# A change to a kernel

A Trainium2 kernel in Tile for eight cores. Each change is traced through the code before it is run; then its result is given, and at the end why.

## The inputs

From the reference program:

~~~python
kernel_name = 'mk_xattn_ffn_d2_seqx_r4_08d087'
~~~

The reference program's inputs, by name, type and shape, before any split over the cores:

~~~text
x: bfloat16 [8, 112, 256]
ctx_512: bfloat16 [8, 375, 128]
L0_xattn_Wq: bfloat16 [256, 256]
L0_xattn_bq: bfloat16 [256]
L0_xattn_Wk: bfloat16 [128, 256]
L0_xattn_bk: bfloat16 [256]
L0_xattn_Wv: bfloat16 [128, 256]
L0_xattn_bv: bfloat16 [256]
L0_ffn_gate_W: bfloat16 [8, 256]
L0_ffn_W_gate: bfloat16 [8, 1024, 256]
L0_ffn_W_up: bfloat16 [8, 1024, 256]
L0_ffn_W_down: bfloat16 [8, 256, 1024]
L1_xattn_Wq: bfloat16 [256, 256]
L1_xattn_bq: bfloat16 [256]
L1_xattn_Wk: bfloat16 [128, 256]
L1_xattn_bk: bfloat16 [256]
L1_xattn_Wv: bfloat16 [128, 256]
L1_xattn_bv: bfloat16 [256]
L1_xattn_Wo: bfloat16 [256, 256]
L1_xattn_bo: bfloat16 [256]
L1_ffn_w1: bfloat16 [8, 1024, 256]
L1_ffn_w2: bfloat16 [8, 256, 512]
L1_ffn_router_w: bfloat16 [8, 256]
~~~

## The kernel

This version passes the check below. Lines that stand in the diff are not repeated here, as marked.

~~~python
import numpy as np
# ... lines 2 to 12 stand in the diff
KT = 125
def input_shard_spec():
    return {
        "x": (CORES, None, None),
        "ctx_512": (CORES, None, None),
        "L0_ffn_W_gate": (CORES, None, None),
        "L0_ffn_W_up": (CORES, None, None),
        "L0_ffn_W_down": (CORES, None, None),
        "L1_ffn_w1": (CORES, None, None),
# ... lines 22 to 29 stand in the diff
    return cst, bmk
def kernel(tc, ins, outs):
    nc = tc.nc
    out = outs[0]
# ... lines 34 to 334 stand in the diff
            ix = wk.tile([T, 8], DT.uint32, name="ix" + nm)
            V.max_index(out=ix[:], in_max=mx[:], in_values=vals)
            ixf = wk.tile([T, 2], F32, name="ixf" + nm)
            V.tensor_copy(ixf[:], ix[:, 0:2])
            return mx, ixf
        _, ixf = top2(pi[:], "0")
        wa = wk.tile([T, 8], F32, name="wa")
        V.tensor_scalar(wa[:], iota8[:T], ixf[:, 0:1], pi[:, 0:1], ALU.is_equal, ALU.mult)
        wb = wk.tile([T, 8], F32, name="wb")
# ... lines 344 to 449 stand in the diff
                for m in range(4):
                    for k in range(2):
# ... lines 452 to 471 stand in the diff
~~~

## The check

Each version is built for the chip and then run in the instruction-level simulator with its race detector on. The run must end, and the outputs must be finite and agree with the reference within bounds. A version can fail by a data race, a semaphore race, a deadlock, NaN or inf, wrong values, a read of memory that it has not written, or a refusal by the build. The simulator fills memory that was never written with NaN and refuses most reads of bytes that still belong to an earlier tile. Tile gives a tile its slot at its first write; tiles of one tag take their slots in the order in which the code first writes them, while other ready work may be reordered; a deadlock over slots is found when the kernel is built.

## Change 1, to the kernel above

~~~diff
--- before.py
+++ after.py
@@ -2,11 +2,12 @@
 import ml_dtypes
 import concourse.bass as bass
 from concourse import mybir
+from concourse.masks import make_identity
 DT = mybir.dt
 AX = mybir.AxisListType
 ALU = mybir.AluOpType
 AF = mybir.ActivationFunctionType
-BF, F32 = DT.bfloat16, DT.float32
+BF, F32, F32R = DT.bfloat16, DT.float32, DT.float32r
 CORES = ("core_a", "core_b", "hbm")
 GROUP = [list(range(8))]
 T, D, KV = 112, 256, 375
@@ -22,8 +23,8 @@
         "L1_ffn_w2": (CORES, None, None),
     }
 def _tables():
-    cst = np.concatenate([np.eye(128), np.tile(np.arange(8), (128, 1))], 1).astype(np.float32)
-    p = np.arange(64)
+    cst = np.tile(np.arange(8), (128, 1)).astype(np.float32)
+    p = np.arange(128)
     rep = (np.arange(8)[:, None] == (p // 8)[None, :]).astype(np.float32)
     big = 1e37 * (1.0 - np.eye(8))
     bmk = np.concatenate([rep, big], 1).astype(np.float32).astype(ml_dtypes.bfloat16)
@@ -34,301 +35,330 @@
     V, S, P, TE = nc.vector, nc.scalar, nc.gpsimd, nc.tensor
     cst_np, bmk_np = _tables()
     cst_d = nc.inline_tensor(cst_np, name="cst_tab")
-    idb_d = nc.inline_tensor(np.eye(128, dtype=np.float32).astype(ml_dtypes.bfloat16), name="idb_tab")
     bmk_d = nc.inline_tensor(bmk_np, name="bmk_tab")
+    ET = mybir.EngineType
     with (
         tc.tile_pool(name="w", bufs=1) as w,
         tc.tile_pool(name="work", bufs=2) as wk,
         tc.tile_pool(name="ps", bufs=6, space=bass.MemoryType.PSUM) as ps,
         tc.tile_pool(name="pss", bufs=2, space=bass.MemoryType.PSUM) as pss,
+        tc.manual_schedule(engines={ET.PE, ET.Activation, ET.DVE, ET.Pool, ET.SP}),
     ):
         def pt(shape, dtype=F32, name="pt"):
             return ps.tile(shape, dtype, name=name, tag="p")
         def pst(shape, dtype=F32, name="pst"):
             return pss.tile(shape, dtype, name=name, tag="s")
-        x0 = w.tile([T, D], BF, name="x0")
-        nc.sync.dma_start(out=x0[:], in_=ins["x"][0])
+        def load(shape, src, name):
+            t = w.tile(shape, BF, name=name)
+            nc.sync.dma_start(out=t[:], in_=src)
+            return t
+        brow = w.tile([1, 7, D], BF, name="brow")
+        bnames = ["L0_xattn_bq", "L0_xattn_bk", "L0_xattn_bv", "L1_xattn_bq", "L1_xattn_bk", "L1_xattn_bv", "L1_xattn_bo"]
+        def bload(i):
+            nc.sync.dma_start(out=brow[:, i, :], in_=ins[bnames[i]][:].unsqueeze(0))
+        x0 = load([T, D], ins["x"][0], "x0")
+        ctx = load([KT, 3, 128], ins["ctx_512"][0].rearrange("(k p) d -> p k d", p=KT), "ctx")
+        wk0 = load([128, D], ins["L0_xattn_Wk"][:, :], "wk0")
+        bload(1)
+        bload(0)
+        wq0 = load([128, 2, D], ins["L0_xattn_Wq"][:, :].rearrange("(k p) e -> p k e", p=128), "wq0")
+        wv0 = load([128, D], ins["L0_xattn_Wv"][:, :], "wv0")
+        bload(2)
+        gw = load([8, D], ins["L0_ffn_gate_W"][:, :], "gw")
+        wgn = load([128, 8, D], ins["L0_ffn_W_gate"][0].rearrange("(m p) d -> p m d", p=128), "wgn")
+        wun = load([128, 8, D], ins["L0_ffn_W_up"][0].rearrange("(m p) d -> p m d", p=128), "wun")
+        w1n = load([128, 8, D], ins["L1_ffn_w1"][0].rearrange("(m p) d -> p m d", p=128), "w1n")
+        w2n = load([128, 2, 512], ins["L1_ffn_w2"][0].rearrange("(k p) f -> p k f", p=128), "w2n")
+        wdn = load([128, 2, 1024], ins["L0_ffn_W_down"][0].rearrange("(k p) f -> p k f", p=128), "wdn")
+        bmk = load([8, 136], bmk_d[:, :], "bmk")
+        rw = load([8, D], ins["L1_ffn_router_w"][:, :], "rw")
+        wk1 = load([128, D], ins["L1_xattn_Wk"][:, :], "wk1")
+        wq1 = load([128, 2, D], ins["L1_xattn_Wq"][:, :].rearrange("(k p) e -> p k e", p=128), "wq1")
+        wv1 = load([128, D], ins["L1_xattn_Wv"][:, :], "wv1")
+        wo1 = load([128, 2, D], ins["L1_xattn_Wo"][:, :].rearrange("(k p) e -> p k e", p=128), "wo1")
+        iota8 = w.tile([128, 8], F32, name="iota8")
+        nc.sync.dma_start(out=iota8[:], in_=cst_d[:, :])
+        for i in (3, 4, 5, 6):
+            bload(i)
         idb = w.tile([128, 128], BF, name="idb")
-        nc.scalar.dma_start(out=idb[:], in_=idb_d[:, :])
-        ctx = w.tile([KT, 3, 128], BF, name="ctx")
-        nc.scalar.dma_start(out=ctx[:], in_=ins["ctx_512"][0].rearrange("(k p) d -> p k d", p=KT))
-        wq0 = w.tile([128, 2, D], BF, name="wq0")
-        nc.sync.dma_start(out=wq0[:], in_=ins["L0_xattn_Wq"][:, :].rearrange("(k p) e -> p k e", p=128))
-        wk0 = w.tile([128, D], BF, name="wk0")
-        nc.scalar.dma_start(out=wk0[:], in_=ins["L0_xattn_Wk"][:, :])
-        brow = w.tile([1, 7, D], BF, name="brow")
-        for i, n in enumerate(["L0_xattn_bq", "L0_xattn_bk", "L0_xattn_bv", "L1_xattn_bq", "L1_xattn_bk", "L1_xattn_bv", "L1_xattn_bo"]):
-            (nc.sync if i % 2 == 0 else nc.scalar).dma_start(out=brow[:, i, :], in_=ins[n][:].unsqueeze(0))
-        wv0 = w.tile([128, D], BF, name="wv0")
-        nc.sync.dma_start(out=wv0[:], in_=ins["L0_xattn_Wv"][:, :])
-        cst = w.tile([128, cst_np.shape[1]], F32, name="cst")
-        nc.scalar.dma_start(out=cst[:], in_=cst_d[:, :])
-        idf, iota8 = cst[:, 0:128], cst[:, 128:136]
-        gw = w.tile([8, D], BF, name="gw")
-        nc.sync.dma_start(out=gw[:], in_=ins["L0_ffn_gate_W"][:, :])
-        rw = w.tile([8, D], BF, name="rw")
-        nc.scalar.dma_start(out=rw[:], in_=ins["L1_ffn_router_w"][:, :])
-        wgn = w.tile([128, 8, D], BF, name="wgn")
-        nc.sync.dma_start(out=wgn[:], in_=ins["L0_ffn_W_gate"][0].rearrange("(m p) d -> p m d", p=128))
-        wun = w.tile([128, 8, D], BF, name="wun")
-        nc.scalar.dma_start(out=wun[:], in_=ins["L0_ffn_W_up"][0].rearrange("(m p) d -> p m d", p=128))
-        wdn = w.tile([128, 2, 1024], BF, name="wdn")
-        nc.sync.dma_start(out=wdn[:], in_=ins["L0_ffn_W_down"][0].rearrange("(k p) f -> p k f", p=128))
-        w1n = w.tile([128, 8, D], BF, name="w1n")
-        nc.scalar.dma_start(out=w1n[:], in_=ins["L1_ffn_w1"][0].rearrange("(m p) d -> p m d", p=128))
-        w2n = w.tile([128, 2, 512], BF, name="w2n")
-        nc.sync.dma_start(out=w2n[:], in_=ins["L1_ffn_w2"][0].rearrange("(k p) f -> p k f", p=128))
-        wq1 = w.tile([128, 2, D], BF, name="wq1")
-        nc.sync.dma_start(out=wq1[:], in_=ins["L1_xattn_Wq"][:, :].rearrange("(k p) e -> p k e", p=128))
-        wk1 = w.tile([128, D], BF, name="wk1")
-        nc.scalar.dma_start(out=wk1[:], in_=ins["L1_xattn_Wk"][:, :])
-        wv1 = w.tile([128, D], BF, name="wv1")
-        nc.scalar.dma_start(out=wv1[:], in_=ins["L1_xattn_Wv"][:, :])
-        wo1 = w.tile([128, 2, D], BF, name="wo1")
-        nc.sync.dma_start(out=wo1[:], in_=ins["L1_xattn_Wo"][:, :].rearrange("(k p) e -> p k e", p=128))
-        bmk = w.tile([8, 72], BF, name="bmk")
-        nc.sync.dma_start(out=bmk[:], in_=bmk_d[:, :])
+        make_identity(nc, idb[:])
+        idf = w.tile([128, 128], F32, name="idf")
+        make_identity(nc, idf[:])
         ones = w.tile([1, 512], BF, name="ones")
         V.memset(ones[:], 1.0)
-        S.preload_act_table_set("natural_log_exp_and_others")
+        S.preload_act_table_set("exp_and_others")
         lnk = w.tile([128, 1], F32, name="lnk")
         V.memset(lnk[:], -float(np.log(128.0)))
-        epst = w.tile([128, 1], F32, name="epst")
-        V.memset(epst[:], 1e-5)
-        def layernorm(xin, dst, nm):
+        mhalf = w.tile([128, 1], F32, name="mhalf")
+        V.memset(mhalf[:], -0.5)
+        ebase = w.tile([128, 8], F32, name="ebase")
+        V.memset(ebase[:], float(np.e))
+        def ln_stats(xin, nm):
             st = wk.tile([T, 6], F32, name="st_" + nm)
             V.bn_stats(out=st[:], in_=xin)
             mv = wk.tile([T, 2], F32, name="mv_" + nm)
             V.bn_aggr(out=mv[:], in_=st[:])
             rs = wk.tile([T, 1], F32, name="rs_" + nm)
-            S.activation(rs[:], mv[:, 1:2], AF.Ln, bias=epst[:T]); S.activation(rs[:], rs[:], AF.Exp, scale=-0.5)
+            P.scalar_tensor_tensor(rs[:], mv[:, 1:2], 1e-5, mhalf[:T], ALU.add, ALU.pow)
+            return mv, rs
+        def ln_apply(dst, xin, mv, rs):
             V.tensor_scalar(dst, xin, mv[:, 0:1], rs[:], ALU.subtract, ALU.mult)
-        def transpose_bf(src, n, nm):
-            t = pt([128, 2, n], BF, name="tp_" + nm)
+        def transpose2(src, n, ident, dtype, nm):
+            t = pt([128, 2, n], dtype, name="tp_" + nm)
             for k in range(2):
-                TE.transpose(t[:, k, :], src[:, k * 128:(k + 1) * 128], idb[:n, :n])
+                TE.transpose(t[:, k, :], src[:, k * 128:(k + 1) * 128], ident[:n, :n])
             return t
-        def evac(i, o, a):
-            if i % 2 == 0:
-                V.tensor_copy(o, a)
-            else:
-                S.copy(o, a)
-        ctxT = w.tile([128, KV], BF, name="ctxT")
+        def allgather(dst, src):
+            with tc.collective(replica_groups=GROUP, shared_outs=[dst], sems=1) as cc:
+                (r,) = cc.sems
+                n = cc.remote_dma_broadcast_einops(dst, src, remote_sem=r, repeat="R p f -> S p R f")
+                cc.wait_inc(r, n, acquire=[dst])
+        mv, rs = ln_stats(x0[:], "l0")
+        kps0 = [pt([128, KV], name="kp") for m in range(2)]
         cps = pt([128, 3, 128], BF, name="ctxps")
         for k in range(3):
             TE.transpose(cps[:, k, 0:KT], ctx[:, k, :], idb[:KT, :KT])
-        V.tensor_copy(ctxT[:].rearrange("p (k t) -> p k t", k=3), cps[:, :, 0:KT])
+        ctxT = w.tile([128, KV], BF, name="ctxT")
+        S.copy(ctxT[:].rearrange("p (k t) -> p k t", k=3), cps[:, :, 0:KT])
         xn = wk.tile([T, D], BF, name="xn")
-        layernorm(x0[:], xn[:], "l0")
-        xps = transpose_bf(xn, T, "xn0")
+        ln_apply(xn[:], x0[:], mv, rs)
+        for m in range(2):
+            TE.matmul(kps0[m][:], wk0[:, m * 128:(m + 1) * 128], ctxT[:], start=True, stop=False)
+        xps = transpose2(xn, T, idb, BF, "xn0")
         xnT = w.tile([128, 2, T], BF, name="xnT0")
         V.tensor_copy(xnT[:], xps[:])
-        qT = w.tile([128, 2, T], BF, name="qT0")
-        kT = w.tile([128, 2, KV], BF, name="kT0")
+        kT = w.tile([128, 2, KV], F32R, name="kT0")
         for m in range(2):
-            kp = pt([128, KV], name="kp")
-            TE.matmul(kp[:], wk0[:, m * 128:(m + 1) * 128], ctxT[:], start=True, stop=False)
-            TE.matmul(kp[:], brow[:, 1, m * 128:(m + 1) * 128], ones[:, 0:KV], start=False, stop=True)
-            S.copy(kT[:, m, :], kp[:])
+            TE.matmul(kps0[m][:], brow[:, 1, m * 128:(m + 1) * 128], ones[:, 0:KV], start=False, stop=True)
+            S.copy(kT[:, m, :], kps0[m][:])
         qp = pt([128, 2, T], name="qp")
         for m in range(2):
+            TE.matmul(qp[:, m, :], brow[:, 0, m * 128:(m + 1) * 128], ones[:, 0:T], start=True, stop=False)
             for k in range(2):
-                TE.matmul(qp[:, m, :], wq0[:, k, m * 128:(m + 1) * 128], xnT[:, k, :], start=(k == 0), stop=False)
-            TE.matmul(qp[:, m, :], brow[:, 0, m * 128:(m + 1) * 128], ones[:, 0:T], start=False, stop=True)
+                TE.matmul(qp[:, m, :], wq0[:, k, m * 128:(m + 1) * 128], xnT[:, k, :], start=False, stop=(k == 1))
+        qT = w.tile([128, 2, T], F32R, name="qT0")
         V.tensor_copy(qT[:], qp[:])
         sp = pt([T, KV], name="sp")
         for m in range(2):
             TE.matmul(sp[:], qT[:, m, :], kT[:, m, :], start=(m == 0), stop=(m == 1))
         nmx = wk.tile([T, 1], F32, name="nmx")
         V.tensor_reduce(nmx[:], sp[:], AX.X, ALU.max, negate=True)
-        pr = wk.tile([T, KV], BF, name="pr")
-        rsum = wk.tile([T, 1], F32, name="rsum")
-        S.activation(pr[:], sp[:], AF.Exp, bias=nmx[:], accum_out=rsum[:])
         v0 = w.tile([KT, 3, D], BF, name="v0")
+        vps = []
         for k in range(3):
             vp = pt([KT, D], name="vp")
             TE.matmul(vp[:], ctxT[:, k * KT:(k + 1) * KT], wv0[:], start=True, stop=False)
             TE.matmul(vp[:], ones[:, 0:KT], brow[:, 2, :], start=False, stop=True)
-            evac(k, v0[:, k, :], vp[:])
-        rrec = wk.tile([T, 1], F32, name="rrec")
-        V.reciprocal(rrec[:], rsum[:])
+            vps.append(vp)
+        pr = wk.tile([T, KV], BF, name="pr")
+        rsum = wk.tile([T, 1], F32, name="rsum")
+        S.activation(pr[:], sp[:], AF.Exp, bias=nmx[:], accum_out=rsum[:])
+        V.tensor_copy(v0[:, 0, :], vps[0][:])
+        V.tensor_copy(v0[:, 1, :], vps[1][:])
+        S.copy(v0[:, 2, :], vps[2][:])
         pps = pt([KT, 3, T], BF, name="pps")
         for k in range(3):
             TE.transpose(pps[:, k, :], pr[:, k * KT:(k + 1) * KT], idb[:T, :T])
         pT = wk.tile([KT, 3, T], BF, name="pT")
         V.tensor_copy(pT[:], pps[:])
+        rrec = wk.tile([T, 1], F32, name="rrec")
+        V.reciprocal(rrec[:], rsum[:])
         op = pt([T, D], name="op")
         for k in range(3):
             TE.matmul(op[:], pT[:, k, :], v0[:, k, :], start=(k == 0), stop=(k == 2))
         x1 = w.tile([T, D], F32, name="x1")
         V.scalar_tensor_tensor(x1[:], op[:], rrec[:], x0[:], ALU.mult, ALU.add)
-        def wT8(src, nm):
+        def tbank(eng, dst, pairs):
+            t = pt([128, 8, 128], BF, name="wtp")
+            for i, src in enumerate(pairs):
+                TE.transpose(t[:, i, :], src, idb[:])
+            (S.copy if eng is S else V.tensor_copy)(dst, t[:, 0:len(pairs), :])
+        wgT = w.tile([128, 8, 2, 128], BF, name="wgT")
+        wuT = w.tile([128, 8, 2, 128], BF, name="wuT")
+        wdT = w.tile([128, 8, D], BF, name="wdT")
+        w1s = [w.tile([128, 1024], BF, name=f"w1s{k}") for k in range(2)]
+        w2s = w.tile([128, 1024], BF, name="w2s")
+        def t_gu(eng, dst, src, hh):
+            tbank(eng, dst[:, 4 * hh:4 * hh + 4].rearrange("p m k f -> p (m k) f"),
+                  [src[:, 4 * hh + m, k * 128:(k + 1) * 128] for m in range(4) for k in range(2)])
+        def wT8(src, nm, scale):
             t = pt([128, 2, 8], BF, name="t8" + nm)
             for k in range(2):
                 TE.transpose(t[:, k, :], src[:, k * 128:(k + 1) * 128], idb[:8, :8])
             r = w.tile([128, 2, 8], F32, name="gT" + nm)
-            V.tensor_copy(r[:], t[:])
+            V.tensor_scalar(r[:], t[:], scale, None, ALU.mult)
             return r
-        gwT = wT8(gw, "g")
-        rwT = wT8(rw, "r")
-        def ln_router(xin, wt, nm):
-            xf = wk.tile([T, D], F32, name="xf" + nm)
-            layernorm(xin[:], xf[:], nm)
-            tp = pt([128, 2, T], F32, name="tpf" + nm)
-            for k in range(2):
-                TE.transpose(tp[:, k, :], xf[:, k * 128:(k + 1) * 128], idf[:T, :T])
-            xb = w.tile([128, 2, T], BF, name="xbT" + nm)
-            S.copy(xb[:], tp[:])
-            xt = wk.tile([128, 2, T], F32, name="xfT" + nm)
-            V.tensor_copy(xt[:], tp[:])
-            lg = pst([T, 8], name="lg" + nm)
-            for k in range(2):
-                TE.matmul(lg[:], xt[:, k, :], wt[:, k, :], start=(k == 0), stop=(k == 1))
-            return xb, lg
-        xb1, lg = ln_router(x1, gwT, "f0")
+        mv, rs = ln_stats(x1[:], "f0")
+        t_gu(S, wgT, wgn, 0)
+        gwT = wT8(gw, "g", -20.0)
+        xf = wk.tile([T, D], F32, name="xf")
+        ln_apply(xf[:], x1[:], mv, rs)
+        tp = transpose2(xf, T, idf, F32, "f0")
+        xt = wk.tile([128, 2, T], F32, name="xfT")
+        V.tensor_copy(xt[:], tp[:])
+        xb1 = w.tile([128, 2, T], BF, name="xbT1")
+        S.copy(xb1[:], tp[:])
+        lg = pst([T, 8], name="lg0")
+        for k in range(2):
+            TE.matmul(lg[:], xt[:, k, :], gwT[:, k, :], start=(k == 0), stop=(k == 1))
+        rmx = wk.tile([T, 1], F32, name="rmx")
+        V.tensor_reduce(rmx[:], lg[:], AX.X, ALU.max)
+        la = w.tile([T, 8], F32, name="la")
+        V.tensor_scalar(la[:], lg[:], rmx[:], None, ALU.subtract)
+        Lt = w.tile([T, 8, 8], F32, name="Lt")
         XT = w.tile([128, 8, 2 * T], BF, name="XT")
-        with tc.collective(replica_groups=GROUP, shared_outs=[XT[:]], sems=1) as cc:
-            (r,) = cc.sems
-            n = cc.remote_dma_broadcast_einops(XT[:], xb1[:].rearrange("p k t -> p (k t)"), remote_sem=r, repeat="R p f -> S p R f")
-            cc.wait_inc(r, n, acquire=[XT[:]])
-        mn = wk.tile([T, 1], F32, name="mn")
-        V.tensor_reduce(mn[:], lg[:], AX.X, ALU.min)
-        mn20 = wk.tile([T, 1], F32, name="mn20")
-        V.tensor_scalar(mn20[:], mn[:], 20.0, None, ALU.mult)
-        ex8 = wk.tile([T, 8], F32, name="ex8")
-        es8 = wk.tile([T, 1], F32, name="es8")
-        S.activation(ex8[:], lg[:], AF.Exp, bias=mn20[:], scale=-20.0, accum_out=es8[:])
-        lse = wk.tile([T, 1], F32, name="lse")
-        S.activation(lse[:], es8[:], AF.Ln)
-        off = wk.tile([T, 1], F32, name="off")
-        V.tensor_tensor(off[:], mn20[:], lse[:], ALU.subtract)
-        la = w.tile([T, 8], F32, name="la")
-        V.tensor_scalar(la[:], lg[:], -20.0, off[:], ALU.mult, ALU.add)
-        Lt = w.tile([T, 8, 8], F32, name="Lt")
-        with tc.collective(replica_groups=GROUP, shared_outs=[Lt[:]], sems=1) as cc:
-            (r,) = cc.sems
-            n = cc.remote_dma_broadcast_einops(Lt[:], la[:], remote_sem=r, repeat="R p f -> S p R f")
-            cc.wait_inc(r, n, acquire=[Lt[:]])
-        tctr = [0]
-        def tbank(dst, pairs):
-            t = pt([128, 8, 128], BF, name="wtp")
-            for i, src in enumerate(pairs):
-                TE.transpose(t[:, i, :], src, idb[:])
-            evac(tctr[0], dst, t[:, 0:len(pairs), :])
-            tctr[0] += 1
-        wgT = w.tile([128, 2, 1024], BF, name="wgT")
-        wuT = w.tile([128, 2, 1024], BF, name="wuT")
-        wdT = w.tile([128, 8, D], BF, name="wdT")
-        w1s = [w.tile([128, 1024], BF, name=f"w1s{k}") for k in range(2)]
-        w2s = w.tile([128, 1024], BF, name="w2s")
-        for src, dst in ((wgn, wgT), (wun, wuT)):
-            for k in range(2):
-                tbank(dst[:, k, :].rearrange("p (m f) -> p m f", m=8), [src[:, m, k * 128:(k + 1) * 128] for m in range(8)])
+        allgather(Lt[:], la[:])
+        allgather(XT[:], xb1[:].rearrange("p k t -> p (k t)"))
+        t_gu(V, wuT, wun, 0)
+        t_gu(S, wgT, wgn, 1)
+        t_gu(V, wuT, wun, 1)
+        for k in range(2):
+            tbank((V, S)[k], w1s[k][:].rearrange("p (m f) -> p m f", m=8), [w1n[:, m, k * 128:(k + 1) * 128] for m in range(8)])
+        tbank(V, w2s[:].rearrange("p (a d) -> p a d", a=8),
+              [w2n[:, k, m * 128:(m + 1) * 128] for m in range(4) for k in range(2)])
         for hh in range(2):
-            tbank(wdT[:, 4 * hh:4 * hh + 4, :].rearrange("p m (k d) -> p (m k) d", k=2),
+            tbank((S, V)[hh], wdT[:, 4 * hh:4 * hh + 4, :].rearrange("p m (k d) -> p (m k) d", k=2),
                   [wdn[:, k, (4 * hh + m) * 128:(4 * hh + m + 1) * 128] for m in range(4) for k in range(2)])
-        for k in range(2):
-            tbank(w1s[k][:].rearrange("p (m f) -> p m f", m=8), [w1n[:, m, k * 128:(k + 1) * 128] for m in range(8)])
-        tbank(w2s[:].rearrange("p (a d) -> p a d", a=8),
-              [w2n[:, k, m * 128:(m + 1) * 128] for m in range(4) for k in range(2)])
+        rwT = wT8(rw, "r", 1.0)
+        wkp = w.tile([128, 16, 32], BF, name="wkp")
+        P.memset(wkp[:], 0.0)
+        bkp = w.tile([1, 16, 32], BF, name="bkp")
+        P.memset(bkp[:], 0.0)
+        P.memset(bkp[:, :, 16:17], 1.0)
+        wqp = w.tile([128, 2, 16, 32], BF, name="wqp")
+        P.memset(wqp[:], 0.0)
+        bqp = w.tile([1, 16, 32], BF, name="bqp")
+        P.memset(bqp[:], 0.0)
+        v1 = w.tile([KT, 3, 16, 17], BF, name="v1")
+        P.memset(v1[:], 1.0)
+        msc = w.tile([T, 16, 32], BF, name="msc")
+        P.memset(msc[:], 0.0)
+        P.tensor_copy(wkp[:, :, 0:16], wk1[:].rearrange("p (h d) -> p h d", h=16))
+        P.tensor_copy(bkp[:, :, 0:16], brow[:, 4, :].rearrange("p (h d) -> p h d", h=16))
+        P.tensor_scalar(bqp[:, :, 0:16], brow[:, 3, :].rearrange("p (h d) -> p h d", h=16), 0.25, None, ALU.mult)
         WF = []
         for i, src in enumerate([w1s[0], w1s[1], w2s]):
             wf = w.tile([128, 8, 1024], BF, name=f"WF{i}")
-            with tc.collective(replica_groups=GROUP, shared_outs=[wf[:]], sems=1) as cc:
-                (r,) = cc.sems
-                n = cc.remote_dma_broadcast_einops(wf[:], src[:], remote_sem=r, repeat="R p f -> S p R f")
-                cc.wait_inc(r, n, acquire=[wf[:]])
+            allgather(wf[:], src[:])
             WF.append(wf)
-        wkp = w.tile([128, 16, 32], BF, name="wkp")
-        P.memset(wkp[:], 0.0)
-        P.tensor_copy(wkp[:, :, 0:16], wk1[:].rearrange("p (h d) -> p h d", h=16))
-        bkp = w.tile([1, 16, 32], BF, name="bkp")
-        P.memset(bkp[:], 0.0)
-        P.memset(bkp[:, :, 16:17], 1.0)
-        P.tensor_copy(bkp[:, :, 0:16], brow[:, 4, :].rearrange("p (h d) -> p h d", h=16))
-        wqp = w.tile([128, 2, 16, 32], BF, name="wqp")
-        P.memset(wqp[:], 0.0)
         for k in range(2):
             P.tensor_scalar(wqp[:, k, :, 0:16], wq1[:, k, :].rearrange("p (h d) -> p h d", h=16), 0.25, None, ALU.mult)
-        bqp = w.tile([1, 16, 32], BF, name="bqp")
-        P.memset(bqp[:], 0.0)
-        P.tensor_scalar(bqp[:, :, 0:16], brow[:, 3, :].rearrange("p (h d) -> p h d", h=16), 0.25, None, ALU.mult)
-        kT1 = w.tile([128, 4, KV], BF, name="kT1")
-        for g in range(4):
-            kp = pt([128, KV], name="kp1")
-            TE.matmul(kp[:], wkp[:, 4 * g:4 * g + 4, :].rearrange("p a b -> p (a b)"), ctxT[:], start=True, stop=False)
-            TE.matmul(kp[:], bkp[:, 4 * g:4 * g + 4, :].rearrange("p a b -> p (a b)"), ones[:, 0:KV], start=False, stop=True)
-            evac(g, kT1[:, g, :], kp[:])
-        v1 = w.tile([KT, 3, 16, 17], BF, name="v1")
-        P.memset(v1[:], 1.0)
-        for k in range(3):
-            vp = pt([KT, D], name="vp1")
-            TE.matmul(vp[:], ctxT[:, k * KT:(k + 1) * KT], wv1[:], start=True, stop=False)
-            TE.matmul(vp[:], ones[:, 0:KT], brow[:, 5, :], start=False, stop=True)
-            evac(k, v1[:, k, :, 0:16], vp[:].rearrange("p (h d) -> p h d", h=16))
+        units = [(m, hf) for m in range(8) for hf in range(2)]
+        hT = w.tile([128, 8, 8 * T], BF, name="hT")
+        ysend = w.tile([T, 8, D], BF, name="ysend")
+        pgs, pus, sgs, yps = {}, {}, {}, {}
+        def gu_half(i, part):
+            m, hf = units[i]
+            pp = pt([128, 448], name="gu")
+            wt_ = (wgT, wuT)[part]
+            for k in range(2):
+                TE.matmul(pp[:].rearrange("p (r t) -> p r t", r=4), wt_[:, m, k, :],
+                          XT[:, 4 * hf:4 * hf + 4, k * T:(k + 1) * T], start=(k == 0), stop=(k == 1))
+            if part == 0:
+                sg_ = wk.tile([128, 448], BF, name="silu", bufs=4)
+                S.activation(sg_[:], pp[:], AF.Silu)
+                sgs[i] = sg_
+            else:
+                pus[i] = pp
+        def hmul(i, half):
+            m, hf = units[i]
+            c = slice(half * 224, half * 224 + 224)
+            V.tensor_tensor(hT[:, m, hf * 448 + half * 224:hf * 448 + half * 224 + 224], sgs[i][:, c], pus[i][:, c], ALU.mult)
+        def y_half(rr, half):
+            if half == 0:
+                yps[rr] = pt([T, D], name="yp")
+            for m in range(4 * half, 4 * half + 4):
+                TE.matmul(yps[rr][:], hT[:, m, rr * T:(rr + 1) * T], wdT[:, m, :], start=(m == 0), stop=(m == 7))
+            if half == 1:
+                S.copy(ysend[:, rr, :], yps[rr][:])
+        E0 = wk.tile([T, 8, 8], F32, name="E0")
+        S.activation(E0[:], Lt[:], AF.Exp)
         cm1 = wk.tile([T, 8], F32, name="cm1")
         V.tensor_reduce(cm1[:], Lt[:].rearrange("p r e -> p e r"), AX.X, ALU.max)
         cmt = pst([8, T], name="cmt")
         TE.transpose(cmt[:], cm1[:], idf[:T, :T])
         cm8 = wk.tile([8, 1], F32, name="cm8")
         V.tensor_reduce(cm8[:], cmt[:], AX.X, ALU.max)
-        cmw = wk.tile([8, T], F32, name="cmw")
-        V.tensor_copy(cmw[:], cm8[:].to_broadcast([8, T]))
         cmb = pst([T, 8], name="cmb")
-        TE.matmul(cmb[:], cmw[:], idf[:8, :8], start=True, stop=True)
-        cmB = wk.tile([T, 8], F32, name="cmB")
-        V.tensor_copy(cmB[:], cmb[:])
+        TE.matmul(cmb[:], cm8[:].to_broadcast([8, T]), idf[:8, :8], start=True, stop=True)
+        r0 = wk.tile([T, 8], F32, name="r0")
+        V.tensor_reduce(r0[:], E0[:], AX.X, ALU.add)
         D1 = wk.tile([T, 8, 8], F32, name="D1")
-        V.tensor_tensor(D1[:], Lt[:], cmB[:].unsqueeze(1).to_broadcast([T, 8, 8]), ALU.subtract)
+        V.tensor_tensor(D1[:], Lt[:], cmb[:].unsqueeze(1).to_broadcast([T, 8, 8]), ALU.subtract)
         KTb = wk.tile([T, 8, 8], BF, name="KTb")
         S.activation(KTb[:], D1[:], AF.Exp, bias=lnk[:T])
         do = wk.tile([T, 8], F32, name="do")
-        V.tensor_tensor(do[:], la[:], cmB[:], ALU.subtract)
+        V.tensor_tensor(do[:], la[:], cmb[:], ALU.subtract)
         Ko = wk.tile([T, 8], F32, name="Ko")
         S.activation(Ko[:], do[:], AF.Exp)
-        KR = wk.tile([T, 8, 8, 8], BF, name="KR")
-        V.tensor_copy(KR[:], KTb[:].unsqueeze(2).to_broadcast([T, 8, 8, 8]))
+        S.preload_act_table_set("silu_and_others")
+        u = wk.tile([T, 8], BF, name="u")
+        with nc.allow_low_precision("scaling vectors of the matrix balancing"):
+            V.reciprocal(u[:], r0[:])
+        KR = wk.tile([T, 576], BF, name="KR")
+        V.memset(KR[:, 512:576], 0.0)
+        V.tensor_copy(KR[:, 0:512].rearrange("p (r a e) -> p r a e", r=8, a=8), KTb[:].unsqueeze(2).to_broadcast([T, 8, 8, 8]))
+        gu_half(0, 0)
         kps = pst([64, T], BF, name="kps")
         TE.transpose(kps[:], KTb[:].rearrange("p r e -> p (r e)"), idb[:T, :T])
+        gu_half(0, 1)
         Kf = wk.tile([64, T], BF, name="Kf")
         V.tensor_scalar(Kf[:], kps[:], 128.0, None, ALU.mult)
-        u = wk.tile([T, 8], BF, name="u")
-        V.memset(u[:], 1.0)
+        def mask():
+            sc = pst([128, 8], name="sc")
+            TE.matmul(sc[:], bmk[:, 0:128], bmk[:, 128:136], start=True, stop=False)
+            return sc
+        sc = mask()
         V8 = None
+        work = [(gu_half, i, h) for i in range(1, 16) for h in range(2)] + [(y_half, rr, h) for rr in range(8) for h in range(2)]
+        hm = [(i, h) for i in range(16) for h in range(2)]
+        wi = hi = 0
         for it in range(20):
-            sc = pst([64, 8], name="sc")
-            TE.matmul(sc[:], bmk[:, 0:64], bmk[:, 64:72], start=True, stop=False)
             for rr in range(8):
-                TE.matmul(sc[:], KR[:, rr].rearrange("p a b -> p (a b)"), u[:, rr:rr + 1].to_broadcast([T, 8]), start=False, stop=(rr == 7))
+                TE.matmul(sc[:], KR[:, 64 * rr:64 * rr + 128], u[:, rr:rr + 1].to_broadcast([T, 8]), start=False, stop=(rr == 7))
+            f, a, b = work[wi]
+            f(a, b)
+            wi += 1
             if it == 19:
                 break
             V8 = wk.tile([64, 8], BF, name="V8")
             with nc.allow_low_precision("scaling vectors of the matrix balancing"):
-                V.reciprocal(V8[:], sc[:])
+                V.reciprocal(V8[:], sc[0:64, :])
+            if hi < 32:
+                hmul(*hm[hi])
+                hi += 1
             rp = pst([T, 8], name="rp")
             TE.matmul(rp[:], Kf[:], V8[:], start=True, stop=True)
+            sc = mask()
+            f, a, b = work[wi]
+            f(a, b)
+            wi += 1
             u = wk.tile([T, 8], BF, name="u")
             with nc.allow_low_precision("scaling vectors of the matrix balancing"):
                 V.reciprocal(u[:], rp[:])
+            if hi < 32:
+                hmul(*hm[hi])
+                hi += 1
+            if it == 16:
+                S.preload_act_table_set("exp_and_others")
         v20 = wk.tile([8, 1], F32, name="v20")
         V.reciprocal(v20[:], sc[0:8, 0:1])
-        v19w = wk.tile([8, T], BF, name="v19w")
-        P.tensor_copy(v19w[:], V8[0:8, 0:1].to_broadcast([8, T]))
-        vb19 = pst([T, 8], name="vb19")
-        TE.matmul(vb19[:], v19w[:], idb[:8, :8], start=True, stop=True)
+        v19f = wk.tile([8, 1], F32, name="v19f")
+        V.tensor_copy(v19f[:], V8[0:8, 0:1])
+        vb = pst([T, 2, 8], name="vb")
+        TE.matmul(vb[:, 0, :], v19f[:].to_broadcast([8, T]), idf[:8, :8], start=True, stop=True)
+        TE.matmul(vb[:, 1, :], v20[:].to_broadcast([8, T]), idf[:8, :8], start=True, stop=True)
+        for f, a, b in work[wi:]:
+            f(a, b)
         kv = wk.tile([T, 8], F32, name="kv")
-        V.tensor_tensor(kv[:], Ko[:], vb19[:], ALU.mult)
+        V.tensor_tensor(kv[:], Ko[:], vb[:, 0, :], ALU.mult)
         uo = wk.tile([T, 1], F32, name="uo")
         V.tensor_reduce(uo[:], kv[:], AX.X, ALU.add)
         V.reciprocal(uo[:], uo[:])
         ku = wk.tile([T, 8], F32, name="ku")
         V.tensor_scalar(ku[:], Ko[:], uo[:], 1.0 / 128, ALU.mult, ALU.mult)
-        v20w = wk.tile([8, T], F32, name="v20w")
-        V.tensor_copy(v20w[:], v20[:].to_broadcast([8, T]))
-        vb20 = pst([T, 8], name="vb20")
-        TE.matmul(vb20[:], v20w[:], idf[:8, :8], start=True, stop=True)
         pi = wk.tile([T, 8], F32, name="pi")
-        V.tensor_tensor(pi[:], ku[:], vb20[:], ALU.mult)
+        V.tensor_tensor(pi[:], ku[:], vb[:, 1, :], ALU.mult)
         def top2(vals, nm):
             mx = wk.tile([T, 8], F32, name="mx" + nm)
             V.max(out=mx[:], in_=vals)
@@ -344,106 +374,133 @@
         V.tensor_scalar(wb[:], iota8[:T], ixf[:, 1:2], pi[:, 1:2], ALU.is_equal, ALU.mult)
         wt = wk.tile([T, 8], F32, name="wt")
         V.tensor_tensor(wt[:], wa[:], wb[:], ALU.add)
-        hT = w.tile([128, 8, 8 * T], BF, name="hT")
-        for m in range(8):
-            for hf in range(2):
-                pgu = []
-                for wt_ in (wgT, wuT):
-                    pp = pt([128, 448], name="gu")
-                    for k in range(2):
-                        TE.matmul(pp[:].rearrange("p (r t) -> p r t", r=4), wt_[:, k, m * 128:(m + 1) * 128],
-                                  XT[:, 4 * hf:4 * hf + 4, k * T:(k + 1) * T], start=(k == 0), stop=(k == 1))
-                    pgu.append(pp)
-                sg_ = wk.tile([128, 448], BF, name="silu", bufs=3)
-                S.activation(sg_[:], pgu[0][:], AF.Silu)
-                V.tensor_tensor(hT[:, m, hf * 448:(hf + 1) * 448], sg_[:], pgu[1][:], ALU.mult)
-        ysend = w.tile([T, 8, D], BF, name="ysend")
-        for rr in range(8):
-            yp = pt([T, D], name="yp")
-            for m in range(8):
-                TE.matmul(yp[:], hT[:, m, rr * T:(rr + 1) * T], wdT[:, m, :], start=(m == 0), stop=(m == 7))
-            S.copy(ysend[:, rr, :], yp[:])
+        diag = w.tile([T, 8, T], BF, name="diag")
+        V.tensor_tensor(diag[:], idb[:T, :T].unsqueeze(1).to_broadcast([T, 8, T]), wt[:].unsqueeze(2).to_broadcast([T, 8, T]), ALU.mult)
         yrecv = w.tile([T, 8, D], BF, name="yrecv")
         with tc.collective(replica_groups=GROUP, shared_outs=[yrecv[:]], sems=1) as cc:
             (r,) = cc.sems
             n = cc.remote_dma_broadcast_einops(yrecv[:], ysend[:], remote_sem=r, rearrange="R p S f -> S p R f")
             cc.wait_inc(r, n, acquire=[yrecv[:]])
-        diag = w.tile([T, 8, T], BF, name="diag")
-        V.tensor_tensor(diag[:], idb[:T, :T].unsqueeze(1).to_broadcast([T, 8, T]), wt[:].unsqueeze(2).to_broadcast([T, 8, T]), ALU.mult)
+        kT1 = w.tile([128, 4, KV], BF, name="kT1")
+        for g in range(4):
+            kp = pt([128, KV], name="kp1")
+            TE.matmul(kp[:], wkp[:, 4 * g:4 * g + 4, :].rearrange("p a b -> p (a b)"), ctxT[:], start=True, stop=False)
+            TE.matmul(kp[:], bkp[:, 4 * g:4 * g + 4, :].rearrange("p a b -> p (a b)"), ones[:, 0:KV], start=False, stop=True)
+            S.copy(kT1[:, g, :], kp[:])
+        for k in range(3):
+            vp = pt([KT, D], name="vp1")
+            TE.matmul(vp[:], ctxT[:, k * KT:(k + 1) * KT], wv1[:], start=True, stop=False)
+            TE.matmul(vp[:], ones[:, 0:KT], brow[:, 5, :], start=False, stop=True)
+            S.copy(v1[:, k, :, 0:16], vp[:].rearrange("p (h d) -> p h d", h=16))
+        woR = w.tile([128, 2, D], F32R, name="woR")
+        V.tensor_copy(woR[:], wo1[:])
         cp = pt([T, D], name="cp")
         for e in range(8):
             TE.matmul(cp[:], diag[:, e, :], yrecv[:, e, :], start=(e == 0), stop=(e == 7))
         x2 = w.tile([T, D], F32, name="x2")
         V.tensor_tensor(x2[:], cp[:], x1[:], ALU.add)
-        xn1 = wk.tile([T, D], BF, name="xn")
-        layernorm(x2[:], xn1[:], "l1")
-        xps = transpose_bf(xn1, T, "xn1")
+        qp = pt([128, 4, T], name="qp1")
+        mv, rs = ln_stats(x2[:], "l1")
+        xn = wk.tile([T, D], BF, name="xn")
+        ln_apply(xn[:], x2[:], mv, rs)
+        xps = transpose2(xn, T, idb, BF, "xn1")
         xnT1 = w.tile([128, 2, T], BF, name="xnT1")
         V.tensor_copy(xnT1[:], xps[:])
         qT1 = w.tile([128, 4, T], BF, name="qT1")
-        qp = pt([128, 4, T], name="qp1")
         for g in range(4):
+            TE.matmul(qp[:, g, :], bqp[:, 4 * g:4 * g + 4, :].rearrange("p a b -> p (a b)"), ones[:, 0:T], start=True, stop=False)
             for k in range(2):
-                TE.matmul(qp[:, g, :], wqp[:, k, 4 * g:4 * g + 4, :].rearrange("p a b -> p (a b)"), xnT1[:, k, :], start=(k == 0), stop=False)
-            TE.matmul(qp[:, g, :], bqp[:, 4 * g:4 * g + 4, :].rearrange("p a b -> p (a b)"), ones[:, 0:T], start=False, stop=True)
-        V.tensor_copy(qT1[:], qp[:])
-        msc = w.tile([T, 16, 32], BF, name="msc")
-        P.memset(msc[:], 0.0)
+                TE.matmul(qp[:, g, :], wqp[:, k, 4 * g:4 * g + 4, :].rearrange("p a b -> p (a b)"), xnT1[:, k, :], start=False, stop=(k == 1))
+            if g == 0:
+                V.tensor_copy(qT1[:, 0, :], qp[:, 0, :])
+        S.copy(qT1[:, 1:4, :], qp[:, 1:4, :])
         qA = w.tile([128, 4, T], BF, name="qA")
         pT1 = w.tile([KT, 16, 3 * T], BF, name="pT1")
         av = pst([T, 16, 17], name="av")
-        for g in range(4):
-            for j in range(4):
-                sp = pt([T, KV], name="sp1")
-                TE.matmul(sp[:], qT1[32 * j:32 * j + 32, g, :], kT1[32 * j:32 * j + 32, g, :], start=True, stop=True, tile_position=(32 * j, 0))
-                h = 4 * g + j
-                V.tensor_reduce(msc[:, h, 16:17], sp[:], AX.X, ALU.max, negate=True)
-            mp = pt([128, T], name="mp")
+        cat = wk.tile([T, D], F32, name="cat")
+        catT = wk.tile([128, 2, T], F32R, name="catT")
+        sps = {}
+        def s_mm(h):
+            g, j = divmod(h, 4)
+            sp = pt([T, KV], name="sp1")
+            TE.matmul(sp[:], qT1[32 * j:32 * j + 32, g, :], kT1[32 * j:32 * j + 32, g, :], start=True, stop=True, tile_position=(32 * j, 0))
+            sps[h] = sp
+        def s_max(h):
+            V.tensor_reduce(msc[:, h, 16:17], sps.pop(h)[:], AX.X, ALU.max, negate=True)
+        def q_aug(g, lo, hi):
+            mp = pst([128, T], name="mp")
             TE.matmul(mp[:], msc[:, 4 * g:4 * g + 4, :].rearrange("p a b -> p (a b)"), idb[:T, :T], start=True, stop=True)
-            V.tensor_tensor(qA[:, g, :], mp[:], qT1[:, g, :], ALU.add)
-            for j in range(4):
-                h = 4 * g + j
-                st = pt([KT, 3 * T], name="st")
-                for k in range(3):
-                    TE.matmul(st[:, k * T:(k + 1) * T], kT1[32 * j:32 * j + 32, g, k * KT:(k + 1) * KT], qA[32 * j:32 * j + 32, g, :],
-                              start=True, stop=True, tile_position=(32 * j, 0))
-                S.activation(pT1[:, h, :], st[:], AF.Exp)
-            for j in range(4):
-                h = 4 * g + j
-                for k in range(3):
-                    TE.matmul(av[:, h, :], pT1[:, h, k * T:(k + 1) * T], v1[:, k, h, :], start=(k == 0), stop=(k == 2))
-        arec = wk.tile([T, 16], F32, name="arec")
-        V.reciprocal(arec[:], av[:, :, 16])
-        cat = wk.tile([T, D], BF, name="cat")
-        V.tensor_tensor(cat[:].rearrange("p (h d) -> p h d", h=16), av[:, :, 0:16], arec[:].unsqueeze(2).to_broadcast([T, 16, 16]), ALU.mult)
-        cps = transpose_bf(cat, T, "cat")
-        catT = wk.tile([128, 2, T], BF, name="catT")
-        V.tensor_copy(catT[:], cps[:])
+            V.tensor_tensor(qA[lo:hi, g, :], mp[lo:hi, :], qT1[lo:hi, g, :], ALU.add)
+        def st_exp(h):
+            g, j = divmod(h, 4)
+            st = pt([KT, 3 * T], name="st")
+            for k in range(3):
+                TE.matmul(st[:, k * T:(k + 1) * T], kT1[32 * j:32 * j + 32, g, k * KT:(k + 1) * KT], qA[32 * j:32 * j + 32, g, :],
+                          start=True, stop=True, tile_position=(32 * j, 0))
+            S.activation(pT1[:, h, :], st[:], AF.Exp)
+        def av_mm(h):
+            for k in range(3):
+                TE.matmul(av[:, h, :], pT1[:, h, k * T:(k + 1) * T], v1[:, k, h, :], start=(k == 0), stop=(k == 2))
+        def norm(g):
+            arec = wk.tile([T, 4], F32, name="arec")
+            V.reciprocal(arec[:], av[:, 4 * g:4 * g + 4, 16])
+            V.tensor_tensor(cat[:, 64 * g:64 * g + 64].rearrange("p (h d) -> p h d", h=4), av[:, 4 * g:4 * g + 4, 0:16],
+                            arec[:].unsqueeze(2).to_broadcast([T, 4, 16]), ALU.mult)
+        def cat_t(k):
+            t = pt([128, T], F32, name="catp")
+            TE.transpose(t[:], cat[:, k * 128:(k + 1) * 128], idf[:T, :T])
+            V.tensor_copy(catT[:, k, :], t[:])
+        for h in range(4):
+            s_mm(h)
+        for step in range(16):
+            s_max(step)
+            if step + 4 < 16:
+                s_mm(step + 4)
+            if step in (4, 8, 12):
+                q_aug(step // 4 - 1, 0, 128)
+            if step == 14:
+                q_aug(3, 0, 64)
+            if step >= 6:
+                st_exp(step - 6)
+            if step >= 8:
+                av_mm(step - 8)
+        q_aug(3, 64, 128)
+        st_exp(10)
+        st_exp(11)
+        for h in range(8):
+            if h + 8 >= 12:
+                st_exp(h + 8)
+            if h + 8 >= 14 and False:
+                pass
+            if h < 4:
+                pass
+        for h in range(8, 12):
+            av_mm(h)
+        norm(0)
+        norm(1)
+        cat_t(0)
+        norm(2)
+        for h in range(12, 16):
+            av_mm(h)
+        norm(3)
+        cat_t(1)
         op = pt([T, D], name="op1")
+        TE.matmul(op[:], ones[:, 0:T], brow[:, 6, :], start=True, stop=False)
         for k in range(2):
-            TE.matmul(op[:], catT[:, k, :], wo1[:, k, :], start=(k == 0), stop=False)
-        TE.matmul(op[:], ones[:, 0:T], brow[:, 6, :], start=False, stop=True)
+            TE.matmul(op[:], catT[:, k, :], woR[:, k, :], start=False, stop=(k == 1))
+        S.preload_act_table_set("silu_and_others")
         x3 = w.tile([T, D], F32, name="x3")
         V.tensor_tensor(x3[:], op[:], x2[:], ALU.add)
-        xb3, lg = ln_router(x3, rwT, "f1")
-        lgs = wk.tile([T, 8], F32, name="lgs")
-        V.tensor_copy(lgs[:], lg[:])
-        mx, ixf = top2(lgs[:], "1")
-        nm = wk.tile([T, 1], F32, name="nm1")
-        V.tensor_scalar(nm[:], mx[:, 0:1], -1.0, None, ALU.mult)
-        ex = wk.tile([T, 8], F32, name="ex1")
-        es = wk.tile([T, 1], F32, name="es1")
-        S.activation(ex[:], lgs[:], AF.Exp, bias=nm[:], accum_out=es[:])
-        mk = wk.tile([T, 8], F32, name="mk1")
-        V.tensor_scalar(mk[:], iota8[:T], ixf[:, 0:1], None, ALU.is_equal)
-        mk2 = wk.tile([T, 8], F32, name="mk2")
-        V.scalar_tensor_tensor(mk2[:], iota8[:T], ixf[:, 1:2], mk[:], ALU.is_equal, ALU.add)
-        erec = wk.tile([T, 1], F32, name="erec")
-        V.reciprocal(erec[:], es[:])
-        comb = wk.tile([T, 8], F32, name="comb")
-        V.scalar_tensor_tensor(comb[:], ex[:], erec[:], mk2[:], ALU.mult, ALU.mult)
-        acc = x3
-        for e in range(8):
+        mv, rs = ln_stats(x3[:], "f1")
+        xf = wk.tile([T, D], F32, name="xf")
+        ln_apply(xf[:], x3[:], mv, rs)
+        tp = transpose2(xf, T, idf, F32, "f1")
+        xb3 = w.tile([128, 2, T], BF, name="xbT3")
+        S.copy(xb3[:], tp[:])
+        xt = wk.tile([128, 2, T], F32, name="xfT")
+        V.tensor_copy(xt[:], tp[:])
+        gus, h1s = {}, {}
+        def gu1(e):
             pgu = []
             for part in range(2):
                 pp = pt([128, 4, T], name="gu1")
@@ -452,20 +509,50 @@
                         c0 = (part * 4 + m) * 128
                         TE.matmul(pp[:, m, :], WF[k][:, e, c0:c0 + 128], xb3[:, k, :], start=(k == 0), stop=(k == 1))
                 pgu.append(pp)
-            sg_ = wk.tile([128, 4, T], BF, name="silu1", bufs=3)
-            S.activation(sg_[:], pgu[0][:], AF.Silu)
+                if part == 0:
+                    sg_ = wk.tile([128, 4, T], BF, name="silu1", bufs=3)
+                    S.activation(sg_[:], pp[:], AF.Silu)
             h1 = wk.tile([128, 4, T], BF, name="h1", bufs=3)
             V.tensor_tensor(h1[:], sg_[:], pgu[1][:], ALU.mult)
+            h1s[e] = h1
+        acc = [x3]
+        def y1(e):
             yp = pt([T, D], name="y1")
             for m in range(4):
-                TE.matmul(yp[:], h1[:, m, :], WF[2][:, e, m * 256:(m + 1) * 256], start=(m == 0), stop=(m == 3))
-            last = e == 7
-            nacc = w.tile([T, D], BF if last else F32, name=f"acc{e}")
-            V.scalar_tensor_tensor(nacc[:], yp[:], comb[:, e:e + 1], acc[:], ALU.mult, ALU.add)
-            acc = nacc
+                TE.matmul(yp[:], h1s[e][:, m, :], WF[2][:, e, m * 256:(m + 1) * 256], start=(m == 0), stop=(m == 3))
+            nacc = w.tile([T, D], BF if e == 7 else F32, name=f"acc{e}")
+            V.scalar_tensor_tensor(nacc[:], yp[:], comb[:, e:e + 1], acc[0][:], ALU.mult, ALU.add)
+            acc[0] = nacc
+        lg = pst([T, 8], name="lg1")
+        for k in range(2):
+            TE.matmul(lg[:], xt[:, k, :], rwT[:, k, :], start=(k == 0), stop=(k == 1))
+        lgs = wk.tile([T, 8], F32, name="lgs")
+        V.tensor_copy(lgs[:], lg[:])
+        mx = wk.tile([T, 8], F32, name="mx1")
+        V.max(out=mx[:], in_=lgs[:])
+        dl = wk.tile([T, 8], F32, name="dl")
+        V.tensor_scalar(dl[:], lgs[:], mx[:, 0:1], None, ALU.subtract)
+        ex = wk.tile([T, 8], F32, name="ex1")
+        P.tensor_tensor(ex[:], ebase[:T], dl[:], ALU.pow)
+        ix = wk.tile([T, 8], DT.uint32, name="ix1")
+        V.max_index(out=ix[:], in_max=mx[:], in_values=lgs[:])
+        ixf = wk.tile([T, 2], F32, name="ixf1")
+        V.tensor_copy(ixf[:], ix[:, 0:2])
+        gu1(0)
+        mk = wk.tile([T, 8], F32, name="mk1")
+        V.tensor_scalar(mk[:], iota8[:T], ixf[:, 0:1], None, ALU.is_equal)
+        mk2 = wk.tile([T, 8], F32, name="mk2")
+        V.scalar_tensor_tensor(mk2[:], iota8[:T], ixf[:, 1:2], mk[:], ALU.is_equal, ALU.add)
+        es = wk.tile([T, 1], F32, name="es1")
+        V.tensor_reduce(es[:], ex[:], AX.X, ALU.add)
+        erec = wk.tile([T, 1], F32, name="erec")
+        V.reciprocal(erec[:], es[:])
+        comb = wk.tile([T, 8], F32, name="comb")
+        V.scalar_tensor_tensor(comb[:], ex[:], erec[:], mk2[:], ALU.mult, ALU.mult)
+        for e in range(1, 8):
+            gu1(e)
+            y1(e - 1)
+        y1(7)
         allo = w.tile([T, 8, D], BF, name="allo")
-        with tc.collective(replica_groups=GROUP, shared_outs=[allo[:]], sems=1) as cc:
-            (r,) = cc.sems
-            n = cc.remote_dma_broadcast_einops(allo[:], acc[:], remote_sem=r, repeat="R p f -> S p R f")
-            cc.wait_inc(r, n, acquire=[allo[:]])
+        allgather(allo[:], acc[0][:])
         nc.sync.dma_start(out=out[:, :, :].rearrange("r p f -> p r f"), in_=allo[:])
~~~

### Trace

1. The hunks, in order.
 - Imports and tables: `make_identity` and `F32R` arrive; `cst` shrinks to the iota; `rep` grows to 128 columns, so `bmk` is [8,136].
 - Context: `tc.manual_schedule` over five engines; pools are unchanged (`ps` 6 banks tag "p", `pss` 2 banks tag "s").
 - Loads: all on `nc.sync`, through `load`/`bload`, but for `iota8`.
 - Layernorm: Ln/Exp replaced by `P.scalar_tensor_tensor(... ALU.add, ALU.pow)`.
 - Attention 0: `qT`, `kT` in F32R; bias matmuls are reordered.
 - Router and balancing: `gwT` scaled by -20, `la` shifted by its row max, `u` starts at `1/r0`, `KR` is [T,576], `sc` is [128,8]; FFN work is interleaved in the loop.
 - Attention 1: software pipeline over 16 heads, `mp` moved to tag "s", F32R for `catT`/`woR`.
 - FFN 1: `P.tensor_tensor(... pow)` replaces Exp; the y matmul trails by one expert.

2. Names and first writers. `idb` and `idf` are filled by `make_identity` before the first `TE.transpose`. `iota8` has its own DMA of `cst_d`, [128,8] on both sides. The `bnames` order equals the old list, so `brow` indices 0 to 6 keep their meaning; all seven are loaded: 1, 0, 2, then 3 to 6. `mhalf`, `ebase`, `lnk`, `ones` have memsets. Nothing is read under a name without a writer.

3. Pool operands. `P.scalar_tensor_tensor(rs[:], mv[:, 1:2], 1e-5, mhalf[:T], ...)` takes only SBUF. `P.tensor_tensor(ex[:], ebase[:T], dl[:], ALU.pow)` is likewise SBUF [T,8], with `lgs` already evacuated. The Trainium skill's PSUM page bars GpSimd from PSUM, and neither touches it. The base values are variance + 1e-5 > 0 and e, so no NaN arises from the power. Whether the builder admits pow on this engine is not shown; this remains a small risk.

4. F32R. `kT` and `qT` are both F32R and written by `S.copy`/`V.tensor_copy`, so both matmul operands agree. `catT` and `woR` also agree; the bias matmul into `op1` is BF with BF, and each instruction is uniform. The output of `sp` is [112,375] fp32 = 1500 bytes, within a bank. The odd width 375 with this dtype raises a question; the Trainium skill does not say that it is refused. It remains a residual build risk.

5. VectorE inputs from PSUM. The PSUM page says a second PSUM tensor input reads as zeros. `D1`: `Lt` SBUF, `cmb` PSUM. `do`: `la`, `cmb`. `hmul`: `sgs` SBUF, `pus` PSUM. `kv`: `Ko`, `vb`. `q_aug`: `mp` PSUM, `qT1` SBUF. `norm`: `av` PSUM, `arec` SBUF. Each has one at most.

6. Balancing start. Old `la` was a log-softmax with `u` = 1. New `la` omits the log-sum, but `E0 = exp(Lt)` and `r0` sums over e, so `u = 1/r0` supplies the same row factor. `r0` ≥ 1 because each row's max is 0. The final `uo` cancels any row constant in `Ko`. Same quantity up to bf16 rounding.

7. `KR` widening. At rr=0 the stationary is columns 0..127, at rr=3 192..319, at rr=7 448..575. Columns 512..575 come from `V.memset(KR[:, 512:576], 0.0)`. Rows 64..127 of `sc` receive the next rank's block, a wrong sum; does anything read it? `V.reciprocal(V8[:], sc[0:64, :])` and `sc[0:8, 0:1]` do not. For p≥64 `p // 8` ≥ 8, so `rep` is zero there. Rows 0..63 are the old sums plus the mask.

8. Tag "s" through the loop. `lg0`, `cmt`, `cmb`, `kps`, `sc0`: two slots. `cmt` takes the second slot; `cmb` takes `lg0`'s after `rmx`/`la`; `kps` takes `cmt`'s after `cm8`; `sc0` takes `cmb`'s after `D1` and `do`. `rp0` takes `kps`'s after `Kf`, earlier on Vector. `mask()` for trip 1 needs `sc0` freed: its reader is the `V8` reciprocal, which `rp0` already needs. Trips 8 and 18 are alike. At 19 the loop breaks with `sc` live, and `vb` takes `rp18`'s slot, already read by `u`. No cycle. The open `sc` group shares no bank with gu or y matmuls, which use tag "p".

9. Interleaved work. `work` has 30 gu entries then 16 y entries = 46. Trip `it` (0..14) runs gu of unit it+1, both parts, and `hmul(it, 0)`, `hmul(it, 1)`. Trip 15 runs `y_half(0, 0)`, `hmul(15,0)`, `y_half(0,1)`, `hmul(15,1)`. Does y of rank 0 need unit 15? It reads columns 0..111, hf=0, whose last unit is 14, written in trip 14. Rank 4 first runs in trip 19, after unit 15 (ranks 0..3 take trips 15..18). Trip 19 uses one entry: 39 consumed, and `for f, a, b in work[wi:]` runs the last 7. All of `ysend` is written. Silu tiles live at most two units against `bufs=4`; the last Silu falls in trip 14, before the Exp table preload in trip 16.

10. Transposed weights. `t_gu` lists m outer, k inner, and the destination is `"p m k f -> p (m k) f"`: equal order. Readers use `wt_[:, m, k, :]`. Both hh halves are issued for each table.

11. Head pipeline. `s_mm` 0..3 come first; step s runs `s_max(s)`, `s_mm(s+4)`. `q_aug` for g=0,1,2 sits at steps 4,8,12, after maxima 0..3, 0..7, 0..11. Step 14's `q_aug(3, 0, 64)` reads column 15 still zero from `P.memset(msc[:], 0.0)`, but keeps only rows 0..63, heads 12 and 13, whose maxima exist. The upper half is redone after step 15. `st_exp` runs 0..9 in the loop, 10 and 11 after, then h=4..7 give 12..15. `av_mm` runs 0..7, 8..11, 12..15. The odd `pass` branches do nothing.

12. Slots in that pipeline. Can the `st` tile at step 8 find a "p" bank? Live scores are heads 9..12, four; the previous `st` is freed by an earlier exp, so the fifth and sixth banks serve. Were slots handed out in strict rotation, `st2` would want head 9's bank, whose max is issued later; but slots come from a pool of free ones, so the order of death does not matter. On tag "s", `av` is held from step 8 and later `mp` tiles reuse the other bank after each add. Closed by free-pool allocation.

13. PSUM groups. `qp` and `qp1` open with the bias and close each m or g before the next start flag; the clear removes bits, not data. The two `kps0` groups are in separate banks. `av` heads are complete per group, and norm between groups reads finished columns.

14. Collectives. Every core issues Lt, XT, WF0..2, yrecv, allo in one order, each with its own destination and semaphore, and `wait_inc` acquires the destination. Sources `la`, `xb1`, `w1s`, `w2s`, `ysend`, `acc` sit in `bufs=1` tiles of unique name, not overwritten. Manual order makes no engine wait on its own later instruction in the lines traced.

15. FFN 1. `y1(e-1)` follows `gu1(e)`; `h1` has three buffers and two are live. `comb` is complete before `y1(0)`. `ex = e^(lgs-max)` equals the old Exp.

16. Weighing. No certain fault appeared. The riskiest new access is the pipelined `mp`/`st`/`sp1` bank use, closed by at most six live "p" tiles and two "s" tiles; the residual risk is a build rule on odd-width F32R or Pool pow. A pass is forecast.

Verdict before the run: it passes the check (chance of passing: 77 in 100).

### Result

The version was refused by the build.

~~~text
ValueError: I-176: Engine Pool is invalid for TensorScalarPtr instruction. Must be DVE. A scalar_tensor_tensor runs only on the Vector engine (DVE), and the compiler refuses the program. Use nc.vector.scalar_tensor_tensor
~~~

## Trying a fix

The message names one instruction: a scalar_tensor_tensor (TensorScalarPtr) given to Pool, a form only DVE takes. The line is `P.scalar_tensor_tensor(rs[:], mv[:, 1:2], 1e-5, mhalf[:T], ALU.add, ALU.pow)` in `ln_stats`, put there by change 1 in place of the Ln and Exp pair, and reached first with "l0". Step 3 checked its memory and questioned its pow, not the instruction form. The other printed scalar_tensor_tensor calls are on `V`. A repair must supply (variance + 1e-5) to the power -0.5 without the fused form on Pool. Moving the whole call to `V` would also move pow to an engine where no printed line uses it. Splitting it puts the add on `V` and the power in `P.tensor_tensor`, the form of the `ex` line.

~~~diff
--- before.py
+++ after.py
@@ -100,5 +100,6 @@
             V.bn_aggr(out=mv[:], in_=st[:])
             rs = wk.tile([T, 1], F32, name="rs_" + nm)
-            P.scalar_tensor_tensor(rs[:], mv[:, 1:2], 1e-5, mhalf[:T], ALU.add, ALU.pow)
+            V.tensor_scalar(rs[:], mv[:, 1:2], 1e-5, None, ALU.add)
+            P.tensor_tensor(rs[:], rs[:], mhalf[:T], ALU.pow)
             return mv, rs
         def ln_apply(dst, xin, mv, rs):
~~~

No scalar_tensor_tensor is left on Pool. Both inputs and the output of the new Pool instruction are SBUF [112,1] fp32, and Tile orders the add before the power and the power before `ln_apply`. No tile or bank is added. The refusal came early, so later faults may have been hidden: pow on Pool is still unproved, as are the F32R matmul of odd width 375 and the broadcast stationary operands. These risks leave a pass moderately more likely than not. Chance of passing: 64 in 100.

The patched version was refused by the build.

~~~text
(Matmult: I-210)Source Kernel "test_kernel:timed_kernel"File "kernel.py",line 144 [INTERNAL_ERROR] [NCC_IXCG864] ISA check failed - Please open a support ticket at https:/issues/new. You may also be able to obtain more information using the 'XLA_IR_DEBUG' and 'XLA_HLO_DEBUG' environment variables.
~~~

### A second try, on top of the first

The first fault is gone: the split power passed the refusal I-176, and another fault that it hid now shows. The message names a Matmult at line 144 that fails the ISA check, but not the rule broken. Counted through the diff and the first patch, line 144 is `TE.matmul(sp[:], qT[:, m, :], kT[:, m, :], ...)`. Change 1 made both operands F32R; the moving count and the output width stayed KV = 375. Step 4 raised that odd width, and it is the likely cause, since this is the first F32R matmul and the other one, into `op1`, streams 256 columns. A repair must make count and output even: 376 columns, the last a written copy of key column 0, kept out of the maximum and the sum. This keeps F32R, which F32 operands would give up.

~~~diff
--- before.py
+++ after.py
@@ -129,8 +129,9 @@
         xnT = w.tile([128, 2, T], BF, name="xnT0")
         V.tensor_copy(xnT[:], xps[:])
-        kT = w.tile([128, 2, KV], F32R, name="kT0")
+        kT = w.tile([128, 2, KV + 1], F32R, name="kT0")
         for m in range(2):
             TE.matmul(kps0[m][:], brow[:, 1, m * 128:(m + 1) * 128], ones[:, 0:KV], start=False, stop=True)
-            S.copy(kT[:, m, :], kps0[m][:])
+            S.copy(kT[:, m, 0:KV], kps0[m][:])
+            S.copy(kT[:, m, KV:KV + 1], kps0[m][:, 0:1])
         qp = pt([128, 2, T], name="qp")
         for m in range(2):
@@ -140,9 +141,9 @@
         qT = w.tile([128, 2, T], F32R, name="qT0")
         V.tensor_copy(qT[:], qp[:])
-        sp = pt([T, KV], name="sp")
+        sp = pt([T, KV + 1], name="sp")
         for m in range(2):
             TE.matmul(sp[:], qT[:, m, :], kT[:, m, :], start=(m == 0), stop=(m == 1))
         nmx = wk.tile([T, 1], F32, name="nmx")
-        V.tensor_reduce(nmx[:], sp[:], AX.X, ALU.max, negate=True)
+        V.tensor_reduce(nmx[:], sp[:, 0:KV], AX.X, ALU.max, negate=True)
         v0 = w.tile([KT, 3, D], BF, name="v0")
         vps = []
@@ -154,5 +155,5 @@
         pr = wk.tile([T, KV], BF, name="pr")
         rsum = wk.tile([T, 1], F32, name="rsum")
-        S.activation(pr[:], sp[:], AF.Exp, bias=nmx[:], accum_out=rsum[:])
+        S.activation(pr[:], sp[:, 0:KV], AF.Exp, bias=nmx[:], accum_out=rsum[:])
         V.tensor_copy(v0[:, 0, :], vps[0][:])
         V.tensor_copy(v0[:, 1, :], vps[1][:])
~~~

The matmul now streams 376 columns, and `sp` takes 1504 bytes of its 2048-byte bank. Column 375 of `kT` is written before it is read; `nmx`, `pr` and `rsum` see only the 375 real scores. `kT` grows by 8 bytes per partition. The risks are that the ISA check objected to something other than oddness, and that the later matmuls with broadcast operands or the pow on Pool hide a further refusal. A pass is more likely than not. Chance of passing: 72 in 100.

The patched version passed the check.

The pass confirms that both refusals are gone and that pow in a Pool `tensor_tensor` builds; the patched version was not run on a chip. It does not single out odd width: padding also moved row m = 1 of `kT` from byte 1500 to 1504, and no run separates the two. The patch cures both refusals for the check, keeps F32R, and gives up the single fused instruction; it adds one unused score column and a one-column copy for each row of `kT`. The second try's statement that a repair must make the count even is likewise an inference. The edits of the second try ran only together.

## Why change 1 failed

Two rules of the build decide the case, both from its messages. The instruction form must suit its engine: change 1 gave `scalar_tensor_tensor` in `ln_stats` to Pool, and the build takes that form only on the Vector engine; the earlier layernorm kept this step on ScalarE, as two activations. Each matmul must also pass the ISA check: `qT` and `kT` were BF before the change and `F32R` was not yet defined, so no F32R matmul existed. That the second rule concerns an odd F32R width is likely but not proven, since the message names no operand property.

On a chip. The build refuses this version, so no program exists and nothing reaches a chip.

The trace in hindsight. Step 3 went wrong. It quoted the `P.scalar_tensor_tensor` line, tested only whether its operands lay in SBUF and whether the power could give NaN, and put the remaining doubt on the pow operation. It took for granted that Pool accepts this instruction form. The starting kernel's printed lines give `scalar_tensor_tensor` only to `V`, while Pool carries `memset`, `tensor_copy` and `tensor_scalar`; this was therefore a new pairing of engine and instruction.

Step 16's "No certain fault appeared" was false for the same reason, and its forecast of a pass rested on it. It placed the residual risk on "odd-width F32R or Pool pow". The patched version keeps pow on Pool, so that is not refused. Step 4 had raised the odd width at the matmul where the second refusal fell, and the padded form passes; the runs do not show whether the width, the start of the second row or something else that moved with them was refused. Step 2's "Nothing is read under a name without a writer" stands. Step 9 puts the Exp table preload in trip 16, after the last Silu in trip 14, which agrees with `it == 16`.

To carry over. When a change moves work to Pool, check the instruction form against the engine as well as the operands' memory: the build accepts `scalar_tensor_tensor` only on the Vector engine, while the patched version runs `tensor_tensor` with pow on Pool. When a change also gives a matmul a new dtype, check its widths and row starts again, because the first refusal can hide a second.
